# A change to a kernel

A Trainium2 kernel in raw Bass. Each change is traced through the code before it is run; then its result is given, and at the end why.

## The inputs

From the reference program:

~~~python
kernel_name = 'mk_adj_ffn_d2_adj_r2_1c24be'
~~~

The reference program's inputs, by name, type and shape:

~~~text
x: float32 [4096, 128]
adj: float32 [4096, 4096]
L0_gnn_W_in1: float32 [128, 256]
L0_gnn_b_in1: float32 [256]
L0_gnn_W_out1: float32 [256, 256]
L0_gnn_b_out1: float32 [256]
L0_gnn_W_self1: float32 [128, 256]
L0_gnn_b_self1: float32 [256]
L0_gnn_g1: float32 [256]
L0_gnn_be1: float32 [256]
L0_gnn_W_in2: float32 [256, 128]
L0_gnn_b_in2: float32 [128]
L0_gnn_W_out2: float32 [128, 128]
L0_gnn_b_out2: float32 [128]
L0_gnn_W_self2: float32 [256, 128]
L0_gnn_b_self2: float32 [128]
L0_gnn_g2: float32 [128]
L0_gnn_be2: float32 [128]
L0_ffn_gate_w: float32 [128, 8]
L0_ffn_gate_b: float32 [8]
L0_ffn_w1: float32 [8, 128, 512]
L0_ffn_b1: float32 [8, 512]
L0_ffn_w2: float32 [8, 512, 128]
L0_ffn_b2: float32 [8, 128]
L1_gnn_W: float32 [128]
L1_ffn_route_id: int32 [64]
L1_ffn_Wi: float32 [256, 128]
L1_ffn_bi: float32 [256]
L1_ffn_Wr: float32 [2, 16, 256, 256]
L1_ffn_br: float32 [2, 16, 256]
L1_ffn_Ws: float32 [2, 1, 256, 256]
L1_ffn_bs: float32 [2, 1, 256]
L1_ffn_Wo: float32 [128, 256]
L1_ffn_bo: float32 [128]
~~~

## The kernel

This version passes the check below. Parts that the changes do not touch are left out, as marked.

~~~python
from contextlib import ExitStack
import concourse.bass as bass
from concourse import mybir
F32 = mybir.dt.float32
BF16 = mybir.dt.bfloat16
I8 = mybir.dt.int8
I32 = mybir.dt.int32
U32 = mybir.dt.uint32
ALU = mybir.AluOpType
ACT = mybir.ActivationFunctionType
AX = mybir.AxisListType
ds = bass.ds
P = 128
N = 4096
D = 128
DH = 256
NT = N // P
BT = 4
BW = BT * P
NB = N // BW
HT = NT // 2
HALF = HT * BW
QT = NT // 4
# ... lines 24 to 33 left out
XPARTS = tuple((t, t + BT) for t in range(0, NT, BT))
# ... lines 35 to 60 left out
def build(nc, A, out):
    ctx = ExitStack()
    with ctx:
# ... lines 64 to 73 left out
        S = sb("S", [P, NT * D])
        U = sb("U", [P, NT * D])
        R = sb("R", [P, NT * D])
# ... lines 77 to 86 left out
        rb = sb("rb", [P, NT])
        ne = sb("ne", [P, NT])
        neg_half = sb("neg_half", [P, 8])
# ... lines 90 to 95 left out
        ve = small[:, 32:40]
        rstd = small[:, 40:48]
# ... lines 98 to 174 left out
        H2 = BT // 2
        TAILS2 = [(k, 0, BT) for k in range(NB - 1)] + [(NB - 1, 0, H2), (NB - 1, H2, BT)]
# ... lines 177 to 183 left out
        mv3 = e_rows[0][:, 0:2 * NT]
        rstd3, nm3, ve3 = [e_rows[0][:, NT * i:NT * (i + 1)] for i in range(2, 5)]
# ... lines 186 to 210 left out
        mv0, rstd0, ve0, st0 = z1[:, 0:2 * NT], z1[:, 2 * NT:3 * NT], z1[:, 3 * NT:4 * NT], z1[:, 4 * NT:10 * NT]
# ... lines 212 to 266 left out
        s_agg2 = sem("s_agg2")
        s_front2 = sem("s_front2")
# ... lines 269 to 271 left out
        s_mv2 = sem("s_mv2")
        s_shift = sem("s_shift")
        s_rows = sem("s_rows")
        s_rstd2 = sem("s_rstd2")
# ... lines 276 to 285 left out
        s_idx = sem("s_idx")
        s_sc = sem("s_sc")
# ... lines 288 to 346 left out
        def alone(eng):
            eng.sem_inc(ticks[eng], 1)
# ... lines 349 to 359 left out
        def _(sp):
# ... lines 361 to 375 left out
                sp.dma_start(dst, A[name]).then_inc(s_wts, 16)
            for q in range(4):
                load_quarter(sp, adjc, blk(1), slot_of(1), q)
            def store_thr(k):
                sp.wait_ge(s_clean, k + 1)
                alone(sp)
                sp.dma_start(thr_d[blk(k):blk(k) + 1, :], thr[0:1, :]).then_inc(s_thrst, 16)
            y_rows = y_d.rearrange("(p t) d -> p (t d)", p=P)
            def empty_buffers(k, q):
                if k == 2:
                    for n in range(q * NZ // 4, (q + 1) * NZ // 4):
                        sp.dma_start(y_rows[:, n * BW:(n + 1) * BW], zeros).then_inc(s_fill, 16)
                if k == 3:
                    n = E1 * CAP // 4
                    sp.dma_start(disp_d[q * n:(q + 1) * n, :].rearrange("(p t) r -> p (t r)", p=P), fill).then_inc(s_fill, 16)
            def refill(k):
                for q in range(4):
                    load_quarter(sp, adjc, blk(k), slot_of(k), q)
                    empty_buffers(k, q)
            sp.wait_ge(s_zero, 1)
            for k in range(NB):
                store_thr(k)
                if k + 2 < NB:
                    refill(k + 2)
            sp.wait_ge(s_thrst, 16 * NB)
            def block_inputs(j, slot):
                sp.wait_ge(s_clean2, j - 1)
                alone(sp)
                sp.dma_start(thr2[slot][:, :], thr_d[ds(j, 1), :].to_broadcast([P, BW])).then_inc(s_thr2[slot], 16)
            def load_xb(j):
                sp.wait_ge(s_x1, j + 1)
                alone(sp)
                sp.dma_start(tiles(xb), x_t[:, ds(j * BT, BT), :]).then_inc(s_xb, 16)
            def tail_inputs():
                sp.wait_ge(s_u2u, 2 * NB)
                sp.wait_ge(s_own, NB)
                sp.dma_start(g2, A["g2_bc"]).then_inc(s_wts2, 16)
                sp.dma_start(be2, A["be2_bc"]).then_inc(s_wts2, 16)
                sp.dma_start(gbc, A["gate_b_bc"]).then_inc(s_wts2, 16)
            def refill2(j, slot):
                for n, q in enumerate(ORDER2):
                    if n < 3:
                        sp.wait_ge(s_quart2, (j - 2) * 3 + n + 1)
                    else:
                        sp.wait_ge(s_agg2, j - 1)
                    alone(sp)
                    load_quarter(sp, adjc, j, slot, q)
                    if n == 1:
                        if j == 2:
                            tail_inputs()
                        load_xb(j - 2)
                block_inputs(j, slot)
            for j in range(2, NB):
                refill2(j, 1 - j % 2)
            load_xb(NB - 2)
            for n, q in enumerate(ORDER2):
                if n < 3:
                    sp.wait_ge(s_quart2, (NB - 2) * 3 + n + 1)
                else:
                    sp.wait_ge(s_agg2, NB - 1)
                load_quarter(sp, adjT, 0, 1, q)
            load_xb(NB - 1)
            def load_weights(e, par):
                sp.dma_start(e_w1[par], A["w1"][ds(e, 1)].rearrange("o p f -> (o p) f")).then_inc(s_ein[par], 16)
                sp.dma_start(e_w2[par], A["w2"][ds(e, 1)].rearrange("o p f -> (o p) f")).then_inc(s_ein[par], 16)
                sp.dma_start(e_b1[par], A["b1"][ds(e, 1)].rearrange("o p f -> (o p) f")).then_inc(s_ein[par], 16)
                sp.dma_start(e_b2[par], A["b2_bc"][ds(e, 1)].rearrange("o p f -> (o p) f")).then_inc(s_ein[par], 16)
            sp.wait_ge(s_clean2, NB)
            alone(sp)
            load_weights(0, 0)
            sp.wait_ge(s_agg2, NB)
            sp.wait_ge(s_sc, 16 * (NT - BT))
            sp.dma_start(ring[0][0][:, :], A["Wr"][0]).then_inc(s_ring[0][0], 16)
            sp.dma_start(ring[0][1][:, 0:QUART], A["Wr"][1, :, 0:QUART]).then_inc(s_ring[0][2], 16)
            sp.wait_ge(s_sc, 16 * NT)
            def load_rows(e, par):
                sp.dma_start(tiles(e_rows[par], CT, ROW), disp_t[:, ds(e * CT, CT), :]).then_inc(s_rin[par], 16)
            load_rows(0, 0)
            load_rows(1, 1)
            load_weights(1, 1)
            sp.dma_start(ring[0][1][:, QUART:HALF], A["Wr"][1, :, QUART:HALF]).then_inc(s_ring[0][3], 16)
            for dst, name in F2_INPUTS:
                sp.dma_start(dst, A[name]).then_inc(s_wts3, 16)
            for e in range(2, E1):
                sp.wait_ge(s_xTp, e - 1)
                sp.wait_ge(s_tags, e - 1)
                alone(sp)
                load_rows(e, e % 2)
                sp.wait_ge(s_ye, e)
                alone(sp)
                load_weights(e, e % 2)
            for par in range(2):
                sp.wait_ge(s_sc2[par], 16 * CT * E1 // 2)
            for c, (lo, hi) in enumerate(CHUNKS):
                sp.dma_start(tiles(R[:, lo * D:hi * D], hi - lo), y_t[:, lo:hi, :]).then_inc(s_yin[c], 16)
            for b in range(1, NB):
                for q in range(4):
                    if q < 3:
                        sp.wait_ge(s_quart3, (b - 1) * 3 + q + 1)
                    else:
                        sp.wait_ge(s_agg3, b)
                    alone(sp)
                    load_quarter(sp, adjT, b, 1, q)
            sp.wait_ge(s_out, NB + 1)
            alone(sp)
            store_half(sp, 0)
            sp.wait_ge(s_stored, 16 * (NB - 1))
            for h in range(2):
                sp.wait_ge(s_last[h], 16)
        @block.scalar
        def _(act):
            def check(k, q):
                slot = slot_of(k)
                if q == 0 and k >= 2:
                    act.wait_ge(s_bad, k - 1)
                    alone(act)
                if k == 0:
                    act.wait_ge(s_half[q], 16)
                act.wait_ge(s_ring[slot][q], (k // 2 + 1) * 16)
                alone(act)
                for col in range(q * NC // 2, (q + 1) * NC // 2):
                    src = ring[slot][col // NC][:, col % NC * CW:(col % NC + 1) * CW]
                    act.drain()
                    last = nc.scalar.activation(junk, src, ACT.Gelu, scale=GELU_SCALE, accum_out=csum[slot][:, col:col + 1])
                if q == 3:
                    last.then_inc(s_cnt, 1)
            def evac_hT(k):
                act.wait_ge(s_hTp, k + 1)
                nc.scalar.copy(hT[k % 2], T[0][:, :]).then_inc(s_hT, 1)
            def normalise(k):
                act.wait_ge(s_rstd, k + 1)
                alone(act)
                for t in range(BT):
                    zt = z1[:, t * DH:(t + 1) * DH]
                    last = nc.scalar.activation(zt, zt, ACT.Identity, bias=nm[:, t:t + 1], scale=rstd[:, t:t + 1])
                last.then_inc(s_z, 1)
            def relu_h1(k):
                if k == 0:
                    act.wait_ge(s_wts, 16 * len(WEIGHTS))
                act.wait_ge(s_zT, k + 1)
                for f in range(KH):
                    last = nc.scalar.activation(h1T[:, f * BW:(f + 1) * BW], T[f][:, :], ACT.Relu,
# ... lines 518 to 537 left out
            def tail2(i, sums):
                j, t0, t1 = TAILS2[i - 1]
                cols = slice(t0 * D, t1 * D)
                gates = slice(t0 * E1, t1 * E1)
                if i == NB:
                    act.wait_ge(s_front2, 1)
                else:
                    act.wait_ge(s_agg2, min(i, NB))
# ... lines 546 to 549 left out
                if i >= NB:
                    act.wait_ge(s_shift, i - NB + 1)
                    for t in range(t0, t1):
                        at = j * BW + t * D
                        last = nc.scalar.activation(rows[:, t * ROW:t * ROW + D], S[:, at:at + D], ACT.Identity,
                                                    bias=placed[:, BT + t:BT + t + 1], scale=rstd[:, t:t + 1])
                    last.then_inc(s_rows, 1)
# ... lines 557 to 562 left out
            def expert(e, par):
# ... lines 564 to 567 left out
                if e == E1 - 1:
                    for n, (lo, hi) in enumerate(LPARTS):
# ... lines 570 to 584 left out
            for c, (lo, hi) in enumerate(CHUNKS):
# ... lines 586 to 636 left out
                        src = turned(k, n // SH, s % SH // 2, m)[:, s % 2 * SEG:(s % 2 + 1) * SEG]
                        last = nc.scalar.activation(dst[:, m * BW + s * SEG:m * BW + (s + 1) * SEG], src, ACT.Relu,
                                                    bias=b_r[:, ds(e + (l * KH + m) * E2, 1)])
                    if s % SH == SH - 1:
                        last.then_inc(s_l, 1)
            peeled(act, step3, lambda k: step3(k, 0, 0, True, False))
            act.wait_ge(s_out, NB + 2)
            alone(act)
            store_half(act, 1)
        @block.gpsimd
        def _(pool):
            nc.gpsimd.memset(ident[:, :], 0.0)
            nc.gpsimd.memset(onesb[:, :], 1.0)
            nc.gpsimd.memset(ones[:, :], 1.0)
            nc.gpsimd.memset(neg_half[:, 0:8], -0.5)
            pool.drain()
            nc.gpsimd.affine_select(out=ident[:, :], in_=ident[:, :], compare_op=ALU.not_equal, fill=1.0, base=0,
                                    pattern=[[-1, P]], channel_multiplier=1)
            nc.gpsimd.affine_select(out=tri[:, :], in_=onesb[:, :], compare_op=ALU.is_ge, fill=0.0, base=0,
                                    pattern=[[1, P]], channel_multiplier=-1).then_inc(s_const, 1)
            nc.gpsimd.memset(sel, 0.0)
            def inv_sqrt(n, var, s_in, at_in, s_out, nth, ve=ve, rstd=rstd):
                pool.wait_ge(s_in, at_in)
                alone(pool)
                nc.gpsimd.tensor_scalar(ve[:, 0:n], var, LN_EPS, 0.0, ALU.add, ALU.add).then_inc(s_ve, 1)
                pool.wait_ge(s_ve, nth)
                alone(pool)
                nc.gpsimd.tensor_tensor(rstd[:, 0:n], ve[:, 0:n], neg_half[:, 0:1].to_broadcast([P, n]), ALU.pow).then_inc(s_out, 1)
            mv8 = tiles(mv[:, :], 8, 2)
            nc.gpsimd.memset(at_last, 0.0)
            for c, (lo, hi) in enumerate(XPARTS):
                inv_sqrt(hi - lo, tiles(mv0, NT, 2)[:, lo:hi, 1], s_mv0, c + 1, s_rstd0, c + 1, ve0[:, lo:hi], rstd0[:, lo:hi])
            nc.gpsimd.memset(at_last[:, LAST:D], 1.0)
            nc.gpsimd.affine_select(out=sel, in_=sel, compare_op=ALU.not_equal, fill=1.0, base=-LAST,
                                    pattern=[[0, 1]], channel_multiplier=1)
            nc.gpsimd.affine_select(out=minus, in_=ident[:, :], compare_op=ALU.not_equal, fill=-1.0, base=-LAST,
                                    pattern=[[0, P]], channel_multiplier=1)
            pool.drain()
            nc.gpsimd.tensor_copy(identb, ident[:, :])
            nc.gpsimd.affine_select(out=minus, in_=minus, compare_op=ALU.not_equal, fill=0.0, base=-2 * LAST,
                                    pattern=[[1, P]], channel_multiplier=1).then_inc(s_const, 1)
            nc.gpsimd.memset(zeros, 0.0)
            nc.gpsimd.memset(fill, 0.0)
            pool.drain()
            nc.gpsimd.memset(tiles(fill, 10, ROW)[:, :, D + 1], NOWHERE).then_inc(s_zero, 1)
            def moments(k):
                pool.wait_ge(s_mv, k + 1)
                alone(pool)
                nc.gpsimd.tensor_scalar(ve[:, 0:BT], mv8[:, 0:BT, 1], LN_EPS, 0.0, ALU.add, ALU.add).then_inc(s_ve, 1)
                pool.wait_ge(s_ve, XC + k + 1)
                alone(pool)
                nc.gpsimd.tensor_tensor(rstd[:, 0:BT], ve[:, 0:BT], neg_half[:, 0:1].to_broadcast([P, BT]), ALU.pow)
                pool.drain()
                nc.gpsimd.tensor_tensor(nm, nm, rstd[:, 0:BT], ALU.mult).then_inc(s_rstd, 1)
            def own_T2(k):
                pool.wait_ge(s_u2u, 2 * k + 2)
                alone(pool)
                at = cols_of(k)
                nc.gpsimd.tensor_tensor(tiles(own), tiles(U[:, at]), ne[:, blk(k) * BT:(blk(k) + 1) * BT].unsqueeze(2).to_broadcast([P, BT, D]), ALU.mult)
                pool.drain()
                nc.gpsimd.tensor_tensor(R[:, at], R[:, at], own, ALU.add).then_inc(s_own, 1)
                pool.drain()
            for k in range(NB):
                moments(k)
                own_T2(k)
            pool.wait_ge(s_u2u, 2 * NB)
            nc.gpsimd.iota(w8, pattern=[[0, BT], [-1, E1]], base=E1, channel_multiplier=0, allow_small_or_imprecise_dtypes=True)
            nc.gpsimd.iota(ends, pattern=[[0, BT], [CAP, E1]], base=CAP - 1, channel_multiplier=0, allow_small_or_imprecise_dtypes=True)
# ... lines 705 to 723 stand in the diff
                        pool.wait_ge(s_y, i * 4 + par * 2 + n + 1)
                        alone(pool)
                        for q in range(lo, hi):
                            nc.gpsimd.indirect_dma_start(y_d, bass.IndirectOffsetOnAxis(ap=e_idx[par][:, q:q + 1], axis=0),
                                                         e_y[par][:, q * D:(q + 1) * D], None,
                                                         bounds_check=N - 1, oob_is_err=False).then_inc(s_sc2[par], 16)
            for c, (lo, hi) in enumerate(CHUNKS):
                pool.wait_ge(s_mv3, c + 1)
                alone(pool)
                power = nc.gpsimd.tensor_tensor(rstd3[:, lo:hi], ve3[:, lo:hi], neg_half[:, 0:1].to_broadcast([P, hi - lo]), ALU.pow)
                if c < FIRST:
                    power.then_inc(s_rstd3, 1)
                else:
                    power.then_inc(s_pow3, 1)
                    pool.wait_ge(s_pow3, c - FIRST + 1)
                    alone(pool)
                    nc.gpsimd.tensor_tensor(nm3[:, lo:hi], nm3[:, lo:hi], rstd3[:, lo:hi], ALU.mult).then_inc(s_rstd3, 1)
            def step3(k, slot, rnd, prev, nxt):
                if not prev:
                    return
                powers = k + 8 + XC
                if k < NB:
                    inv_sqrt(BT, mv8[:, 0:BT, 1], s_mv4, k, s_rstd4, powers)
                    pool.wait_ge(s_hn3, k)
                else:
                    for h in range(2):
                        some = slice(h * H2, (h + 1) * H2)
                        inv_sqrt(H2, mv8[:, some, 1], s_mv4, NB + h, s_rstd4, powers + h, ve[:, some], rstd[:, some])
                    pool.wait_ge(s_hn3, NB + 1)
                alone(pool)
                nc.gpsimd.tensor_tensor(tiles(x3), tiles(x3), b_o.unsqueeze(1).to_broadcast([P, BT, D]), ALU.add).then_inc(s_x3b, 1)
                if k == NB:
                    return
                pool.wait_ge(s_out, k + 1)
                alone(pool)
                nc.gpsimd.dma_start(out_t[:, ds((k - 1) * BT, BT), :], tiles(ob)).then_inc(s_stored, 16)
            peeled(pool, step3, lambda k: step3(k, 0, 0, True, False))
        @block.vector
        def _(dve):
            mv8 = tiles(mv[:, :], 8, 2)
            def stats(tile_of, n, first=0):
                for t in range(first, n):
                    nc.vector.bn_stats(st6[:, 6 * t:6 * t + 6], tile_of(t))
                dve.drain()
                for t in range(first, n):
                    last = nc.vector.bn_aggr(mv8[:, t, :], st6[:, 6 * t:6 * t + 6])
                return last
            nc.vector.memset(thr, 0.0)
            nc.vector.memset(ws_, 0.0).then_inc(s_p2, 2)
            nc.vector.memset(nn, 0.0).then_inc(s_t2, 1)
            nc.vector.memset(small[:, 24:26], 0.0).then_inc(s_t2u, 1)
            nc.vector.memset(small[:, 20:24], 0.0).then_inc(s_clean2, 2)
            nc.vector.memset(rw_, 0.0).then_inc(s_x1, 1)
            def normalise_x(c):
                dve.wait_ge(s_rstd0, c + 1)
                alone(dve)
                for t in range(*XPARTS[c]):
                    tile = S[:, t * D:t * D + LAST]
                    last = nc.vector.tensor_scalar(tile, tile, mv0[:, 2 * t:2 * t + 1], rstd0[:, t:t + 1], ALU.subtract, ALU.mult)
                last.then_inc(s_hn, 1)
            def moments_x(c):
                lo, hi = XPARTS[c]
                dve.wait_ge(s_xin[c], 16)
                alone(dve)
                for t in range(lo, hi):
                    nc.vector.bn_stats(st0[:, 6 * t:6 * t + 6], S[:, t * D:(t + 1) * D])
                dve.drain()
                for t in range(lo, hi):
# ... lines 792 to 807 left out
            def verdict(k):
# ... lines 809 to 821 left out
                nc.vector.tensor_tensor(tiles(empties), identb.unsqueeze(1).to_broadcast([P, BT, P]), nn.unsqueeze(2).to_broadcast([P, BT, P]),
                                        ALU.mult).then_inc(s_diag, 1)
            def row_of_sums(src):
# ... lines 825 to 833 left out
                nc.vector.tensor_copy(fix_turn[0:32, :].rearrange("p (b j) -> p b j", b=16, j=32), tot.unsqueeze(2).to_broadcast([32, 16, 32]))
# ... lines 835 to 915 left out
            def layer2_inputs(k):
                dve.drain()
                for u in range(2):
# ... lines 919 to 925 left out
                    nc.vector.tensor_tensor(tiles(U[:, cols], 2), src[:, :, 0:D], b_us[:, 0:D].unsqueeze(1).to_broadcast([P, 2, D]), ALU.add)
                    nc.vector.tensor_tensor(tiles(R[:, cols], 2), src[:, :, D:2 * D], b_us[:, D:2 * D].unsqueeze(1).to_broadcast([P, 2, D]),
# ... lines 928 to 961 left out
                dve.drain()
                out_tiles(k)
                moments(k)
                layer2_inputs(k)
            fold_weights()
            for k in range(1, NB):
                tail(k - 1)
                self_rows(k)
            tail(NB - 1)
            dve.wait_ge(s_own, NB)
            dve.drain()
            def mask2(j, slot, landed):
                for q in range(4):
                    dve.wait_ge(s_ring[slot][q], landed)
                    alone(dve)
                flag = dve.value_load(flags[0:1, ds(j, 1)], min_val=0, max_val=2 * P)
                with dve.If(flag > 0):
                    mask_block(slot, thr2[slot], msk)
                dve.drain().then_inc(s_clean2, 1)
            def lnorm_stats(src, t0, t1):
                stats(src, t1, t0)
                dve.drain()
                nc.vector.tensor_scalar(ve[:, t0:t1], mv8[:, t0:t1, 1], LN_EPS, None, ALU.add).then_inc(s_mv2, 1)
            def lnorm_scale(i, which):
                dve.wait_ge(s_rstd2, i * 2 - 1 + which)
                alone(dve)
            rows3 = tiles(rows, BT, ROW)
            def normed_rows(x1, tiles_of):
                for t in tiles_of:
                    nc.vector.tensor_scalar(rows[:, t * ROW:t * ROW + D], x1[t], mv8[:, t, 0:1], rstd[:, t:t + 1], ALU.subtract, ALU.mult)
            def add_branch(i):
                j, t0, t1 = TAILS2[i - 1]
                some = range(t0, t1)
                cols = slice(t0 * D, t1 * D)
                nc.vector.tensor_copy(rb4[:, t0:t1], rb[:, ds(j * BT + t0, t1 - t0)])
                dve.wait_ge(s_t2, i + 1)
                alone(dve)
                dve.drain()
                for t in some:
                    c = slice(t * D, (t + 1) * D)
                    last = nc.vector.scalar_tensor_tensor(o2[:, c], T[0][:, c], rb4[:, t:t + 1], R[:, ds(j * BW + t * D, D)], ALU.mult, ALU.add)
                last.then_inc(s_t2u, 1)
                dve.drain()
                ot = [o2[:, t * D:(t + 1) * D] for t in range(BT)]
                lnorm_stats(lambda t: ot[t], t0, t1)
                for t in some:
                    nc.vector.scalar_tensor_tensor(ot[t], ot[t], mv8[:, t, 0:1], g2, ALU.subtract, ALU.mult)
                dve.drain()
                lnorm_scale(i, 0)
                for t in some:
                    nc.vector.scalar_tensor_tensor(ot[t], ot[t], rstd[:, t:t + 1], be2, ALU.mult, ALU.add)
                dve.drain()
                dve.wait_ge(s_xb, (j + 1) * 16)
                alone(dve)
                x1 = S[:, ds(j * BW + t0 * D, (t1 - t0) * D)]
                nc.vector.scalar_tensor_tensor(x1, o2[:, cols], 0.0, xb[:, cols], ALU.max, ALU.add).then_inc(s_x1, 1)
                dve.drain()
            def route(i):
                j, t0, t1 = TAILS2[i - 1]
                n = t1 - t0
                gates = slice(t0 * E1, t1 * E1)
                l_, s_, x_, c_, o_, h_ = [v[:, gates] for v in (lg, sc, ex, cw, oh, shift)]
                w_, e_, g_ = [v[:, gates] for v in (w8, ends, gbc)]
                lmax_, esum_, slot_, tok_, over_, limit_, idx_ = [v[:, t0:t1] for v in (lmax, esum, slot_f, tok, over, limit, idx)]
                mean, scale = mv8[:, t0:t1, 0], rstd[:, t0:t1]
                def e3(ap):
                    return tiles(ap, n, E1)
                def bce(ap):
# ... lines 1030 to 1037 stand in the diff
                nc.vector.tensor_tensor(e3(h_), bct(gsum), bce(mean), ALU.mult)
                nc.vector.tensor_copy(rows3[:, t0:t1, D + 1], tok_)
                if i >= NB:
                    nc.vector.tensor_scalar(placed[:, t0:t1], mean, -1.0, None, ALU.mult)
                dve.drain()
                lnorm_scale(i, 1)
                nc.vector.tensor_tensor(e3(h_), e3(h_), bce(scale), ALU.mult)
                if i >= NB:
                    nc.vector.tensor_tensor(placed[:, BT + t0:BT + t1], placed[:, t0:t1], scale, ALU.mult).then_inc(s_shift, 1)
                else:
                    normed_rows(x1, range(t0, t1))
                dve.drain()
                nc.vector.tensor_tensor(h_, g_, h_, ALU.subtract)
                dve.wait_ge(s_lg, i)
                alone(dve)
                nc.vector.tensor_tensor(e3(l_), e3(SR[:, gates]), bce(scale), ALU.mult)
                if i < NB:
                    nc.vector.tensor_scalar(tok_, tok_, float(BW), None, ALU.add)
                dve.drain()
                nc.vector.tensor_tensor(l_, l_, h_, ALU.add)
                dve.drain()
                nc.vector.tensor_reduce(lmax_, e3(l_), AX.X, ALU.max)
                dve.drain()
                nc.vector.tensor_tensor(e3(s_), e3(l_), bce(lmax_), ALU.is_equal)
                dve.drain()
                nc.vector.tensor_tensor(s_, s_, w_, ALU.mult)
                nc.vector.tensor_tensor(e3(l_), e3(l_), bce(lmax_), ALU.subtract).then_inc(s_l2, 1)
                dve.drain()
                nc.vector.tensor_reduce(over_, e3(s_), AX.X, ALU.max)
                dve.drain()
                nc.vector.tensor_tensor(e3(o_), e3(s_), bce(over_), ALU.is_equal).then_inc(s_oh, 1)
                dve.drain()
                nc.vector.tensor_tensor(c_, e_, o_, ALU.mult)
                dve.wait_ge(s_ex, i)
                alone(dve)
                nc.vector.tensor_reduce(esum_, e3(x_), AX.X, ALU.add)
                dve.drain()
                nc.vector.tensor_reduce(limit_, e3(c_), AX.X, ALU.add)
                nc.vector.reciprocal(rows3[:, t0:t1, D], esum_)
                dve.drain()
                dve.wait_ge(s_cum, i)
                alone(dve)
                nc.vector.tensor_tensor(e3(c_), e3(SM[:, gates]), bct(off), ALU.add)
                dve.drain()
                nc.vector.tensor_tensor(c_, c_, o_, ALU.mult)
                dve.drain()
                nc.vector.tensor_reduce(slot_, e3(c_), AX.X, ALU.add)
                dve.drain()
                nc.vector.tensor_tensor(over_, slot_, limit_, ALU.is_gt)
                dve.drain()
                nc.vector.scalar_tensor_tensor(idx_, over_, NOWHERE, slot_, ALU.mult, ALU.add).then_inc(s_idx, 1)
                if i <= NB:
                    totals = SM[:, BT * E1 + t0 * E1:BT * E1 + t1 * E1]
                    nc.vector.tensor_reduce(placed, totals.rearrange("p (t e) -> p e t", t=n, e=E1), AX.X, ALU.add)
                    dve.drain()
                    nc.vector.tensor_tensor(off, off, placed, ALU.add)
                dve.drain()
            dve.wait_ge(s_const, 3)
            dve.wait_ge(s_wts2, 48)
            dve.wait_ge(s_gsum, 1)
            alone(dve)
            nc.vector.tensor_copy(gsum, SR[:, BT * E1:(BT + 1) * E1])
            dve.drain()
            def step2(k, slot, n_rnd):
                add_branch(k)
                dve.wait_ge(s_thr2[slot], n_rnd * 16)
                alone(dve)
                mask2(k + 1, slot, n_rnd * 16 + 64)
# ... lines 1106 to 1111 left out
            dve.wait_ge(s_agg2, NB)
# ... lines 1113 to 1123 left out
            def expert(e, par, rnd):
                def read(n):
# ... lines 1126 to 1128 left out
                    return nc.vector.tensor_tensor(tiles(e_y[par][:, lo * D:hi * D], hi - lo), tiles(YB[n][:, 0:(hi - lo) * D], hi - lo),
                                                   e_b2[par].unsqueeze(1).to_broadcast([P, hi - lo, D]), ALU.add)
# ... lines 1131 to 1192 left out
            def moments_y(c):
# ... lines 1194 to 1202 left out
                last = nc.vector.tensor_scalar(ve3[:, lo:hi], tiles(mv3, NT, 2)[:, lo:hi, 1], LN_EPS, None, ALU.add)
                if c >= FIRST:
                    last = nc.vector.tensor_scalar(nm3[:, lo:hi], tiles(mv3, NT, 2)[:, lo:hi, 0], -1.0, None, ALU.mult)
# ... lines 1206 to 1237 left out
            def relu_rows(k, g):
# ... lines 1239 to 1241 left out
                for m in range(KH):
                    src = (T, PA)[g % 2][m][:, 0:SH * SEG]
                    bias = b_last[:, l * KH + m, s:s + SH].unsqueeze(2).to_broadcast([P, SH, SEG])
# ... lines 1245 to 1250 left out
            def last_hn3():
                for h in range(2):
# ... lines 1253 to 1257 left out
                    stats(lambda t: x3[:, t * D:(t + 1) * D], (h + 1) * H2, h * H2).then_inc(s_mv4, 1)
                for h in range(2):
                    dve.wait_ge(s_rstd4, NB + h)
                    alone(dve)
                    for t in range(h * H2, (h + 1) * H2):
                        c = slice(t * D, (t + 1) * D)
                        last = nc.vector.tensor_scalar(hn3[:, c], x3[:, c], mv8[:, t, 0:1], rstd[:, t:t + 1], ALU.subtract, ALU.mult)
# ... lines 1265 to 1274 left out
            def inner_step3(k):
# ... lines 1276 to 1284 left out
                for t in range(BT):
                    c = slice(t * D, (t + 1) * D)
                    last = nc.vector.tensor_scalar(hn3[:, c], x3[:, c], mv8[:, t, 0:1], rstd[:, t:t + 1], ALU.subtract, ALU.mult)
# ... lines 1288 to 1322 left out
        def _(pe):
# ... lines 1324 to 1333 left out
            def keep_warm(n, moving, bank):
                for _ in range(n):
# ... lines 1336 to 1347 left out
            def products(X, slot, lo, hi, s_quarter, order=range(NT), bank=None):
                out_T = PA[slot if bank is None else bank]
                for n in range(lo, hi):
                    t = order[n]
                    mm = nc.tensor.matmul(out_T[:, :], X[:, t * D:(t + 1) * D], ring[slot][t // HT][:, (t % HT) * BW:(t % HT + 1) * BW],
                                          start=n == 0, stop=n == NT - 1)
                    if n % QT == QT - 1 and n < NT - 1:
                        mm.then_inc(s_quarter, 1)
                return mm
            def products1(k, lo, hi):
                slot = slot_of(k)
                for t in range(lo, hi):
                    if k == 0:
                        for c, (first, _) in enumerate(XPARTS):
# ... lines 1362 to 1369 left out
                    mm = nc.tensor.matmul(PA[k % 2][:, :], S[:, t * D:(t + 1) * D], ring[slot][t // HT][:, (t % HT) * BW:(t % HT + 1) * BW],
                                          start=t == 0, stop=t == NT - 1)
# ... lines 1372 to 1398 left out
                pe.wait_ge(s_hT, min(k + 2, NB))
                for f in range(KH):
                    for t in range(BT):
                        last = nc.tensor.transpose(T[f][:, t * P:(t + 1) * P], z1[:, t * DH + f * P:t * DH + (f + 1) * P], ident[:, :])
                last.then_inc(s_zT, 1)
            def layer2_products(k):
                pe.wait_ge(s_h1T, k + 1)
                for t in range(BT):
                    if t % 2 == 0:
                        pe.wait_ge(s_o1u, k * BT + t + 2)
                    o = O[t // 2][:, (t % 2) * 2 * D:(t % 2 + 1) * 2 * D]
                    for f in range(KH):
                        mm = nc.tensor.matmul(o, h1T[:, f * BW + t * P:f * BW + (t + 1) * P], W_us[:, f, :], start=f == 0, stop=f == KH - 1)
                    if t % 2 == 1:
                        mm.then_inc(s_u2, 1)
            L1_PIECES = ((2, turn_h, 0), (2, column_sums, 1), (4, sum_verdict, 1), (5, empty_cols, 1), (9, out_rows, 1), (19, turn_z, 1),
                         (22, layer2_products, 1), (28, self_rows, 0))
            FIRST_PIECES = ((29, turn_h, 0), (30, lambda k: weight_products(), 0))
            def step(k, pieces):
                done = 0
                for n, piece, back in pieces:
                    if n > done:
                        products1(k, done, n)
                    piece(k - back)
                    done = n
                products1(k, done, NT).then_inc(s_agg, 1)
            pe.wait_ge(s_const, 1)
            for _ in range(WARM):
                nc.tensor.matmul(PA[1][:, 0:P], ident[:, :], ident[:, :], start=True, stop=True)
            step(0, FIRST_PIECES)
            for k in range(1, NB):
                step(k, L1_PIECES if k > 1 else L1_PIECES[:4] + ((6, self_rows, 1),) + L1_PIECES[4:])
            def tail_a(i):
                _, t0, t1 = TAILS2[i - 1]
                pe.wait_ge(s_p2, i + 2)
                pe.wait_ge(s_t2u, i)
                for t in range(t0, t1):
                    last = nc.tensor.transpose(T[0][:, t * P:(t + 1) * P], p2T[:, t * P:(t + 1) * P], ident[:, :])
                last.then_inc(s_t2, 1)
            def tail_b(i):
                j, t0, t1 = TAILS2[i - 1]
                pe.wait_ge(s_x1, i + 1)
                for t in range(t0, t1):
                    at = j * BW + t * P
                    last = nc.tensor.transpose(T[1][:, t * P:(t + 1) * P], S[:, at:at + P], ident[:, :])
                last.then_inc(s_hn2p, 1)
            def tail_c(i):
                _, t0, t1 = TAILS2[i - 1]
                pe.wait_ge(s_hn2T, i)
                for t in range(t0, t1):
                    last = nc.tensor.matmul(SR[:, t * E1:(t + 1) * E1], hnT[:, t * P:(t + 1) * P], wgate[:, :], start=True, stop=True)
                last.then_inc(s_lg, 1)
            def tail_d(i):
                _, t0, t1 = TAILS2[i - 1]
                n = t1 - t0
                pe.wait_ge(s_oh, i)
                nc.tensor.matmul(SM[:, t0 * E1:t1 * E1], tri[:, :], oh[:, t0 * E1:t1 * E1], start=True, stop=False)
                for t in range(1, n):
                    nc.tensor.matmul(SM[:, (t0 + t) * E1:t1 * E1], onesb[:, :], oh[:, t0 * E1:(t1 - t) * E1], start=False, stop=t == n - 1)
                nc.tensor.matmul(SM[:, (BT + t0) * E1:(BT + t1) * E1], onesb[:, :], oh[:, t0 * E1:t1 * E1], start=True, stop=True).then_inc(s_cum, 1)
            def half_products(h, lo, hi):
                for n in range(lo, hi):
                    t = ROWS2[n]
                    at = t % HT * BW + h * HW
                    mm = nc.tensor.matmul(PA[1 - h][:, 0:HW], U[:, t * D:(t + 1) * D], ring[0][t // HT][:, at:at + HW],
                                          start=n == 0, stop=n == NT - 1)
                return mm
            def final_block():
# ... lines 1467 to 1488 stand in the diff
                    pe.wait_ge(s_clean, NB - 1)
                    pe.wait_ge(s_u2u, 2 * (NB - 1))
                    done = 0
                    for n, piece, back in L1_PIECES:
                        if back == 0:
                            continue
                        if n > done:
                            products(U, sl, done, n, s_quart2, ROWS2, slot)
                        piece(NB - 1)
                        done = n
                    pe.wait_ge(s_aT, NB)
                    nc.tensor.matmul(SR[:, BT * E1:(BT + 1) * E1], ones[:, :], wgate[:, :], start=True, stop=True).then_inc(s_gsum, 1)
                    products(U, sl, done, NT - BT, s_quart2, ROWS2, slot)
                    pe.wait_ge(s_u2u, 2 * NB)
                    products(U, sl, NT - BT, NT, s_quart2, ROWS2, slot).then_inc(s_agg2, 1)
                    return
                if k == 1:
                    pe.wait_ge(s_clean, NB)
                pe.wait_ge(s_clean2, k + 1)
                pe.wait_ge(s_p2, k + 1)
                if k == NB - 1:
                    final_block()
                    return
                products(U, sl, 0, 2, s_quart2, ROWS2, slot)
                tail_a(k)
                products(U, sl, 2, 16, s_quart2, ROWS2, slot)
                tail_b(k)
                products(U, sl, 16, 19, s_quart2, ROWS2, slot)
                tail_c(k)
                products(U, sl, 19, 25, s_quart2, ROWS2, slot)
                tail_d(k)
                products(U, sl, 25, NT, s_quart2, ROWS2, slot).then_inc(s_agg2, 1)
            def last2(k):
                tail_a(k + 1)
                keep_warm(3, S[:, 0:BW], PA[0])
                tail_b(k + 1)
                tail_c(k + 1)
                keep_warm(1, S[:, 0:BW], PA[0])
                tail_d(k + 1)
            peeled(pe, step2, last2)
            def turn_rows(par, rnd):
                pe.wait_ge(s_rin[par], rnd * 16 + 16)
                xr = e_rows[par]
                for q in range(CT):
                    bank, c = (T[0], q) if q < BT else (T[1], 0)
                    last = nc.tensor.transpose(bank[:, c * P:(c + 1) * P], xr[:, q * ROW:q * ROW + D], ident[:, :])
                last.then_inc(s_xTp, 1)
            def expert(e, par, rnd, more):
                pe.wait_ge(s_ein[par], rnd * 64 + 64)
                pe.wait_ge(s_xT, e + 1)
                if e == E1 - 1:
                    last_expert(e, par)
                    return
                for q in range(2 * FK):
                    f, c = q // 2, q % 2
                    pe.wait_ge(s_hm, e * (2 * FK) + q + 1)
                    nc.tensor.matmul(HB[q % 4][:, 0:CAP // 2], e_w1[par][:, f * P:(f + 1) * P], e_xT[:, c * CAP // 2:(c + 1) * CAP // 2],
                                     start=True, stop=True).then_inc(s_h1, 1)
                if more:
                    turn_rows(1 - par, rnd + par)
                pe.wait_ge(s_hm, e * (2 * FK) + 2 * FK + 4)
                pe.wait_ge(s_ye, e + 1)
                for bank, (lo, hi) in zip(O, EPARTS):
                    for q in range(lo, hi):
                        c = q - lo
                        for f in range(FK):
                            mm = nc.tensor.matmul(bank[:, c * D:(c + 1) * D], e_hm[:, f * CAP + q * P:f * CAP + (q + 1) * P],
                                                  e_w2[par][:, f * D:(f + 1) * D], start=f == 0, stop=f == FK - 1)
# ... lines 1557 to 1590 left out
            def products3(k, slot, lo, hi):
                for t in range(lo, hi):
                    for c, (first, _) in enumerate(CHUNKS):
# ... lines 1594 to 1600 left out
                    mm = nc.tensor.matmul(PA[slot][:, :], S[:, t * D:(t + 1) * D], ring[1][t // HT][:, (t % HT) * BW:(t % HT + 1) * BW],
                                          start=t == 0, stop=t == NT - 1)
                    if t % QT == QT - 1 and t < NT - 1:
                        mm.then_inc(s_quart3, 1)
                return mm
            def turn_sum_half(h):
                pe.wait_ge(s_oT, NB + 2 + h)
                pe.wait_ge(s_out, NB)
                for t in range(h * H2, (h + 1) * H2):
                    last = nc.tensor.transpose(T[h][:, t * P:(t + 1) * P], oT[:, t * P:(t + 1) * P], ident[:, :])
                last.then_inc(s_oTt, 1)
            def turn_hn3_half(h):
                pe.wait_ge(s_hn3, NB + h)
                for t in range(h * H2, (h + 1) * H2):
# ... lines 1615 to 1678 left out
            TAIL3 = [(2, turn_sum), (10, turn_hn3), (12, h0), (14, lambda k: routed(k, 0)), (17, lambda k: routed(k, 1)),
                     (17, lambda k: turn_routed(k, 0)), (18, lambda k: turn_routed(k, 1)), (21, lambda k: routed(k, 2)),
                     (24, lambda k: routed(k, 3)), (24, lambda k: turn_routed(k, 2)), (25, lambda k: turn_routed(k, 3)),
                     (31, out_proj), (NT, None)]
            def step3(k, slot, rnd, prev, nxt):
                pe.wait_ge(s_oT, k + 1)
                done = 0
                for n, piece in TAIL3:
                    if n > done:
                        mm = products3(k, slot, done, n)
                    if n == NT:
# ... lines 1690 to 1693 left out
            def last3(k):
# ... lines 1695 to 1702 left out
                for _, piece in TAIL3[3:-1]:
                    piece(k)
            peeled(pe, step3, last3)
def kernel(**inputs):
# ... lines 1707 to 1711 left out
    def cols(M):
        return M.reshape(NT, P, NB, BW).transpose(2, 1, 0, 3).reshape(NB, P, NT * BW)
# ... lines 1714 to 1719 left out
    L = {
# ... lines 1721 to 1723 left out
        "x_cols": g["x"].reshape(NT, P, D).transpose(1, 0, 2).reshape(P, NT * D),
# ... lines 1725 to 1761 left out
~~~

## The check

Each version is built for the chip and then run in the instruction-level simulator with its race detector on. The run must end, and the outputs must be finite and agree with the reference within bounds. A version can fail by a data race, a semaphore race, a deadlock, NaN or inf, wrong values, a read of memory that it has not written, or a refusal by the build. The simulator fills memory that was never written with NaN and refuses most reads of bytes that still belong to an earlier tile.

## Change 1, to the kernel above

~~~diff
--- before.py
+++ after.py
@@ -705,19 +705,37 @@
             nc.gpsimd.iota(off, pattern=[[CAP, E1]], base=-1, channel_multiplier=0, allow_small_or_imprecise_dtypes=True)
             nc.gpsimd.iota(tok, pattern=[[P, BT]], base=0, channel_multiplier=1, allow_small_or_imprecise_dtypes=True).then_inc(s_const, 1)
             pool.wait_ge(s_fill, FILLED)
-            for i, (_, t0, t1) in enumerate(TAILS2, 1):
-                for nth in (2 * i - 1, 2 * i):
-                    pool.wait_ge(s_mv2, nth)
-                    alone(pool)
-                    nc.gpsimd.tensor_tensor(rstd[:, t0:t1], ve[:, t0:t1], neg_half[:, 0:1].to_broadcast([P, t1 - t0]), ALU.pow).then_inc(s_rstd2, 1)
-                pool.wait_ge(s_idx, i)
-                if i >= NB:
-                    pool.wait_ge(s_rows, i - NB + 1)
+            def power(i, which):
+                _, t0, t1 = TAILS2[i - 1]
+                pool.wait_ge(s_mv2, 2 * i - 1 + which)
                 alone(pool)
+                nc.gpsimd.tensor_tensor(rstd[:, t0:t1], ve[:, t0:t1], neg_half[:, 0:1].to_broadcast([P, t1 - t0]), ALU.pow).then_inc(s_rstd2, 1)
+            def send(t0, t1):
                 for t in range(t0, t1):
                     nc.gpsimd.indirect_dma_start(disp_d, bass.IndirectOffsetOnAxis(ap=idx[:, t:t + 1], axis=0),
                                                  rows[:, t * ROW:(t + 1) * ROW], None,
                                                  bounds_check=E1 * CAP - 1, oob_is_err=False).then_inc(s_sc, 16)
+            for k in range(1, NB):
+                power(k, 0)
+                power(k, 1)
+                pool.wait_ge(s_idx, k)
+                alone(pool)
+                if k < NB - 1:
+                    send(0, BT)
+            send(0, 2)
+            power(NB, 0)
+            send(2, 3)
+            power(NB, 1)
+            send(3, BT)
+            for h in range(2):
+                i = NB + h
+                if h == 1:
+                    power(i, 0)
+                    power(i, 1)
+                pool.wait_ge(s_idx, i)
+                pool.wait_ge(s_rows, h + 1)
+                alone(pool)
+                send(h * H2, (h + 1) * H2)
             for i in range(E1 // 2):
                 for par in range(2):
                     for n, (lo, hi) in enumerate(parts_of(2 * i + par)):
@@ -1030,8 +1048,9 @@
                     return ap.unsqueeze(2).to_broadcast([P, n, E1])
                 def bct(ap):
                     return ap.unsqueeze(1).to_broadcast([P, n, E1])
+                sent = j * BT if i < NB else j * BT - 1 if i == NB else j * BT + H2
                 if i > 1:
-                    dve.wait_ge(s_sc, j * (16 * BT))
+                    dve.wait_ge(s_sc, 16 * sent)
                     alone(dve)
                 x1 = [S[:, ds(j * BW + t * D, D)] for t in range(BT)]
                 lnorm_stats(lambda t: x1[t], t0, t1)
@@ -1467,22 +1486,22 @@
                 k = NB - 1
                 half_products(0, 0, 4)
                 tail_a(k)
-                half_products(0, 4, 26)
+                half_products(0, 4, 20)
                 tail_b(k)
-                half_products(0, 26, 31)
+                half_products(0, 20, 26)
                 tail_c(k)
-                half_products(0, 31, NT).then_inc(s_front2, 1)
-                half_products(1, 0, 4)
+                half_products(0, 26, NT).then_inc(s_front2, 1)
+                half_products(1, 0, 1)
+                tail_d(k)
+                half_products(1, 1, 3)
                 tail_a(NB)
-                half_products(1, 4, 7)
-                tail_d(k)
-                half_products(1, 7, 19)
+                half_products(1, 3, 16)
                 tail_b(NB)
-                half_products(1, 19, 22)
+                half_products(1, 16, 20)
                 tail_c(NB)
-                half_products(1, 22, 30)
+                half_products(1, 20, 26)
                 tail_d(NB)
-                half_products(1, 30, NT).then_inc(s_agg2, 1)
+                half_products(1, 26, NT).then_inc(s_agg2, 1)
             def step2(k, slot, rnd, prev, nxt):
                 sl = 1 - slot
                 if not prev:
~~~

### Trace

1. The hunks in order.
   - Pool, after `s_fill`: the loop over `TAILS2` becomes `power`, `send`, a loop over k = 1..7, then a hand-ordered end. It touches `rstd`, `ve`, `rows`, `idx`, `disp_d`, `s_mv2`, `s_rstd2`, `s_idx`, `s_rows` and `s_sc`.
   - DVE `route`: the threshold on `s_sc` becomes `16 * sent`, with `sent` = 4j, 4j-1 or 4j+2.
   - PE `final_block`: the pieces move within the two half products, and `tail_d(7)` now precedes `tail_a(8)`. It touches PA, T[0], T[1], SR, SM, `s_front2` and `s_agg2`.

2. Constants: NT = 32, BT = 4, NB = 8, H2 = 2. `TAILS2` holds nine entries: i = 1..7 are (i-1, 0, 4), i = 8 is (7, 0, 2), i = 9 is (7, 2, 4). Scatters in total: 28 + 2 + 2 = 32, which matches the final `sp.wait_ge(s_sc, 16 * NT)` = 512.

3. Pool trips. At k = 1, the powers wait for `s_mv2` 1 and 2, then `s_idx` 1, then four scatters run. k = 4 has powers 7 and 8, `s_idx` 4, scatters 13..16. At k = 7, the powers are 13 and 14, `s_idx` 7 is waited for, and no scatter is in the loop. Then come scatters 25 and 26 (t = 0, 1), power 15, scatter 27 (t = 2), power 16, scatter 28 (t = 3). Next: `s_idx` 8, `s_rows` 1, scatters 29 and 30 (t = 0, 1), powers 17 and 18, `s_idx` 9, `s_rows` 2, scatters 31 and 32. The order of powers is unchanged, so `lnorm_scale` with `i * 2 - 1 + which` still meets its own power.

4. Can the DVE and Pool block each other at i = 8? `add_branch(8)` raises `s_mv2` to 15 and waits for `s_rstd2` 15; Pool gives it after scatter 26. `route(8)` then waits for 16 * 27 = 432. Scatter 27 follows power 15 on Pool with no further wait. So 432 is reached, `lnorm_stats` gives `s_mv2` 16, and power 16 and scatter 28 follow. No cycle.

5. Is 432 exact? Scatter 28 is issued only after power 16, which needs `s_mv2` 16, which the DVE gives after passing 432. So exactly 27 scatters are issued at that wait, and only their full increments meet it. This wait is clean.

6. Does `route(8)` overwrite the source of scatter 28, still unread? It writes `rows3[:, 0:2, ...]` and `idx[:, 0:2]`; ACT writes `rows` for t = 0, 1. Scatter 28 reads `rows` and `idx` at t = 3. The columns are disjoint. `route(9)` writes t = 2, 3 after waiting for 16 * 30 = 480. Scatters 31 and 32 need `s_idx` 9, from the end of `route(9)`, so at 480 exactly 30 are issued and all have landed. The data is protected, and scatters 29 and 30 do not depend on `route(9)`, so there is no deadlock either.

7. For i = 2..7, `sent` = 4j: i = 2 gives 64, i = 7 gives 384. The next block's scatters need `s_idx` i, produced after this wait, so these thresholds keep their meaning.

8. PE order. Is `tail_d(7)` before `tail_a(8)` a cycle? It waits for `s_oh` 7, which `route(7)` gives after `s_lg` 7 from `tail_c(7)`, earlier on PE. Pool waits for `s_idx` 7 before power 15, so `route(7)` ends before `add_branch(8)` can end; nothing in `route(7)` needs `tail_a(8)`. `route(7)` also waits for `s_cum` 7 from this very `tail_d`. `tail_a(8)` waits for `s_p2` 10 and `s_t2u` 8; the first follows `s_front2`, already issued. `tail_b(8)`, `tail_c(8)`, `tail_d(8)` keep their order.

9. PE counts: half 0 covers 0-4, 4-20, 20-26, 26-32. Half 1 covers 0-1, 1-3, 3-16, 16-20, 20-26, 26-32. Both are complete, with start at 0 and stop at 31. The pieces write T[0], T[1], SR and SM, not PA, so their waits order their banks as before. No loss of accumulation.

10. The remaining reader of `s_sc` is SP: `sp.wait_ge(s_agg2, NB)` and then `sp.wait_ge(s_sc, 16 * (NT - BT))`, a threshold of 448. The diff does not alter it. Who can supply those 448 increments? Before the change, the DVE waited for 16 * 28 = 448 in `route(8)`, ahead of everything that leads to `s_idx` 8. So scatter 29 was issued only after scatter 28 had landed in full, and 448 meant scatters 1..28.

11. Now `route(8)` waits for 432 only. Scatter 28 is issued after power 16; scatters 29 and 30 are issued after `s_idx` 8 and `s_rows` 1. Does anything on that path wait for scatter 28 to finish? `s_idx` 8 comes from `route(8)`, whose only `s_sc` wait was at 432. `s_rows` 1 comes from ACT after `s_shift` 1, also from `route(8)`. Pool has no `s_sc` wait, and `alone(pool)` only increments a tick. Lines 546 to 549 of ACT are left out; no printed line shows such a wait.

12. Does issue from one queue order them? The Trainium skill's page "DMA: Bandwidth & Descriptors" states that completion is not ordered between two DMAs through the same engine or queue, and that with two DMAs in flight on one semaphore a wait can pass on the later one's increments before the earlier has fully landed. With scatters 28, 29 and 30 in flight, 448 can be made of 432 plus, say, 10 from scatter 28 and 6 from 29.

13. Is the SP at that wait late enough for it not to matter? `s_agg2` 8 follows `tail_d(8)`, which needs `s_oh` 8, raised in `route(8)` before `s_idx` 8. That orders SP after neither the landing of scatter 28 nor that of 29 and 30. The wait at 448 stands unordered with the increments of 29 and 30. The ring loads it gates do not read `disp_d`, and `load_rows` waits for 512, so the data would stay right; the fault lies in the semaphore alone.

14. Weighing: the data, the counts, the PE order and the slot reuse close. The forecast is a semaphore race at the unchanged SP wait for 448, which different increments can now meet. The remaining doubt is a checker that takes scatters of one Pool queue as completing in order, or an unseen wait on ACT.

Verdict before the run: it fails with a semaphore race (chance of passing: 24 in 100).

### Result

The version failed with a semaphore race.

~~~text
SemaphoreRace: SP (I-275) waits for semaphore $181 s_sc >= 448, which can be met by Pool (I-4221) (incremented it to 448) and also by Pool (I-4230) (incremented it to 480): on hardware the wait may pass after either.
~~~

## Trying a fix

Steps 10 to 13 found this fault: SP (I-275) is the unchanged wait for `s_sc` at 448. The Pool instruction that brings 448 is scatter 28, and the one that brings 480 is scatter 30. A threshold of 480, backed by the wait in `route(9)`, names one set of scatters and still covers 1 to 28.

~~~diff
--- before.py
+++ after.py
@@ -445,5 +445,5 @@
             load_weights(0, 0)
             sp.wait_ge(s_agg2, NB)
-            sp.wait_ge(s_sc, 16 * (NT - BT))
+            sp.wait_ge(s_sc, 16 * (NT - H2))
             sp.dma_start(ring[0][0][:, :], A["Wr"][0]).then_inc(s_ring[0][0], 16)
             sp.dma_start(ring[0][1][:, 0:QUART], A["Wr"][1, :, 0:QUART]).then_inc(s_ring[0][2], 16)
~~~

Scatters 31 and 32 need `s_idx` 9, raised after `route(9)` waits for 480, so they are ordered after every increment that the new SP wait counts. Scatters 29 and 30 need only `route(8)` and ACT, none of which appears to need the gated loads, so a deadlock is unlikely. The DVE thresholds 432 and 480 are exact. What remains is a second fault in the moved PE pieces or in left-out ACT lines. Chance of passing: 88 in 100.

The patched version passed the check.

The run confirms that 480 closes the race in the simulator (the patched version was not run on a chip). The wait now names scatters 1 to 30, and Pool's and PE's new order stays. It orders more than the printed code needs: the two `ring[0]` loads also wait for scatters 29 and 30, and give up that overlap. 432 would be exact too. No other printed wait on `s_sc` needs mending.

## Why change 1 failed

A wait for at least a count is clean when every increment that it did not count is ordered after the wait or after the increments that it counted. The Trainium skill's page "DMA: Bandwidth & Descriptors" gives the ground: DMAs in flight on one semaphore may fill each other's count. Before the change, the wait in `route(8)` gave that order to the SP wait as well. By the printed lines an early pass would harm no data on a chip: the loads read `A["Wr"]`, and `load_rows(0, 0)` waits for all 512.

The trace in hindsight. The forecast was right. Steps 10 to 12 decided it, by following the unchanged SP wait and finding what had ordered scatters 29 and 30 behind scatter 28. Step 11 rested on left-out ACT lines, and step 8's claim that `s_p2` 10 "follows `s_front2`" rested on increments not printed. The result settles the doubt in step 14: the checker does not take scatters of the Pool queue as completing in order. The patched version keeps the DVE waits at 432 and 480 and the new PE order, so it supports steps 4 to 9 in the simulator.

To carry over. When a change lets a later DMA be issued before an earlier one on the same semaphore has landed, recheck every wait on that semaphore, on other engines too, whose threshold falls short of the increments that can then be in flight.
